# A change to a kernel

A Trainium2 kernel in raw Bass. Each change is traced through the code before it is run; then its result is given, and at the end why.

## The kernel

This version passes the check below. Parts that the changes do not touch are left out, as marked.

~~~python
from contextlib import ExitStack
import concourse.bass as bass
from concourse import mybir
fp32 = mybir.dt.float32
int32 = mybir.dt.int32
bf16 = mybir.dt.bfloat16
fp32r = mybir.dt.float32r
ALU = mybir.AluOpType
ACT = mybir.ActivationFunctionType
NP = 128
B, F, K = 2048, 26, 32
H = 128
ND = 16
N1, N2 = 512, 256
TILES = B // NP
Q = NP // K
GROUPS = NP // Q
HALF = GROUPS // 2
UNIT = 2
UNITS = GROUPS // UNIT
BANK = 512
HF = F // 2
def tri(r):
    return r * (r + 1) // 2
NPAIR = tri(HF)
CONST = NPAIR
FIELD0 = 96
ROWS = FIELD0 + HF
ONE = F
TS = F + 1
LOW = 64
UPPER = CONST + 1 - LOW
SMALL = 7
TALL = 10
P28, N28 = 0, HF - 1
NU_LAST, MU_SMALL, MU_TALL = 0, 1, 1 + SMALL
P1, N1S = P28 + N28, 4
CROSS = [(0, 4), (4, 7), (7, 10), (10, 13)]
ONE_UPPER = [(1, 3), (2, 3)]
NPACK = P1 + N1S
KP = 96 + UPPER
V_ONE, V_P1 = 0, 1
V_OTHER = V_P1 + N1S
V_OWN = V_OTHER + HF
V_P28 = V_OWN + HF - SMALL
NV = V_P28 + N28
PARTS = 3
SHORTS = 3
def short_fields(rows):
    return sorted(sorted(range(F), key=lambda f: rows[f])[:SHORTS])
def build(nc, dense_ctx, ids, short_ids, tables, W_top1, b_top1, W_top2, b_top2, W_top3, W1, b1, W2, b2, out):
    ctx = ExitStack()
    with ctx:
        def sb(name, shape, dt=fp32):
            return ctx.enter_context(nc.sbuf_tensor(name, shape, dt))
        def sem(name):
            return ctx.enter_context(nc.semaphore(name))
        SHORT = short_fields([table.shape[0] for table in tables])
        SHORT_ROWS = tables[SHORT[0]].shape[0]
        assert all(tables[f].shape[0] == SHORT_ROWS for f in SHORT)
        CHUNK = max(n for n in range(1, NP + 1) if SHORT_ROWS % n == 0)
        CHUNKS = SHORT_ROWS // CHUNK
        idx = [sb(f"idx{n}", [NP, F], int32) for n in range(2)]
        emb = [sb(f"emb{n}", [NP, F * K]) for n in range(2)]
        embT = [sb(f"embT{n}", [NP, F * GROUPS]) for n in range(2)]
        diag = sb("diag", [NP, GROUPS, Q, F + 1])
        PAIRS_SIZE, PACK_SIZE = 2 * HALF * 2 * ROWS, 2 * NPACK * NP
        work = sb("work", [NP, PAIRS_SIZE + PACK_SIZE])
        pairs = work[:, 0:PAIRS_SIZE].rearrange("p (n g c x) -> p n g c x", n=2, g=HALF, c=2)
        packs = work[:, PAIRS_SIZE:PAIRS_SIZE + PACK_SIZE].rearrange("p (n s b) -> p n s b", n=2, s=NPACK)
        t_area = sb("t_area", [NP, 2 * 2 * TS * NP])
        tsum = t_area[:, :].rearrange("p (n s b) -> p n s b", n=2, s=2 * TS)
        v = sb("v", [NP, NV, H])
        ident = sb("ident", [NP, NP])
        top1_hi, top1_lo = (sb(f"top1_{part}", [NP, 2, N1], fp32r) for part in ("hi", "lo"))
        top1d = sb("top1d", [3 * K, N1 + N2], fp32r)
        top2_hi, top2_lo = (sb(f"top2_{part}", [NP, N1 // NP, N2], fp32r) for part in ("hi", "lo"))
        top3 = sb("top3", [NP, N2])
        b2k = sb("b2k", [NP, 1])
        denseT = sb("denseT", [3 * K, B], fp32r)
        z_hi, z_lo = (sb(f"z_{part}", [NP, 2, 2, NP], fp32r) for part in ("hi", "lo"))
        h1_hi, h1_lo = (sb(f"h1_{part}", [NP, 2, N1], fp32r) for part in ("hi", "lo"))
        y = sb("y", [NP, TILES])
        yT = sb("yT", [TILES, NP])[:, :]
        zero = sb("zero", [NP, 1])
        table_parts = sb("table_parts", [CHUNK, SHORTS, CHUNKS, PARTS, K], bf16)
        ids_all = sb("ids_all", [CHUNK, SHORTS, NP], int32)
        ids_left = sb("ids_left", [CHUNK, SHORTS, NP], bf16)
        onehot = sb("onehot", [CHUNK, CHUNKS, SHORTS, NP], bf16)
        first_row_int, first_row = sb("first_row_int", [NP, 1], int32), sb("first_row", [NP, 1])
        moved = work[:, 0:F * F * HF].rearrange("p (c x y z) -> p c x y z", c=2, x=HF, y=F)
        assert F * F * HF <= PAIRS_SIZE + PACK_SIZE
        T_SIZE = 2 * TS * NP
        cut = [0, 0]
        def part_of_tsum(n, size):
            cut[n] += size
            assert cut[n] <= T_SIZE
            return t_area[:, n * T_SIZE + cut[n] - size:n * T_SIZE + cut[n]]
        w2raw = part_of_tsum(0, H * F).rearrange("p (i m) -> p i m", m=F)
        w1raw = part_of_tsum(0, F * F).rearrange("p (r c) -> p r c", c=F)
        w2T = part_of_tsum(1, F * H).rearrange("p (m h) -> p m h", h=H)
        w1p = part_of_tsum(1, 2 * (NPAIR + 1)).rearrange("p (c x) -> p c x", c=2)
        w1s = [part_of_tsum(1, F * HF).rearrange("p (y z) -> p y z", y=F) for c in range(2)]
        top1_raw = part_of_tsum(0, 2 * N1).rearrange("p (a n) -> p a n", a=2)
        extra0 = sb("extra0", [NP, F, NPAIR])
        raw_tables, raw_left = (part_of_tsum(0, SHORTS * CHUNKS * K)[0:CHUNK, :].rearrange("p (j c k) -> p j c k", j=SHORTS, c=CHUNKS)
                                for n in range(2))
        extra = [extra0[:, :, :], part_of_tsum(1, F * NPAIR).rearrange("p (y x) -> p y x", y=F)]
        dense, dense_hi, dense_lo = (v[:, s:s + TILES * K // H, :].rearrange("p s (t c) -> p (s t) c", c=K)
                                     for s in (0, 4, 8))
        top_raw = v[0:3 * K, 12:12 + (N1 + N2) // H, :].rearrange("p s h -> p (s h)")
        assert 12 + (N1 + N2) // H <= V_OWN
        assert F * F * HF <= PAIRS_SIZE + PACK_SIZE // 2
        top2_raw = packs[:, 1, 0:8, :].rearrange("p (a s) b -> p a (s b)", a=N1 // NP)
        dense_hiT, dense_loT = (packs[:, 1, s:s + TILES * K // NP, :].rearrange("p s (t c) -> p (s t) c", c=K)
                                for s in (8, 12))
        psum = ctx.enter_context(nc.psum_tensor("psum", [NP, 8, BANK], fp32))
        T_BANKS = 3
        z_ps, h2_ps, rows_ps = (psum[:, n, :] for n in (3, 6, 7))
        yT_ps = rows_ps
        h1_ps = psum[:, 4:6, :].rearrange("p c (a n b) -> p (c a) n b", n=2, b=NP)
        w1_in, w2_in, b1_in, b2_in = sem("w1_in"), sem("w2_in"), sem("b1_in"), sem("b2_in")
        dense_in, top_in = sem("dense_in"), sem("top_in")
        idx_in = [sem(f"idx_in{n}") for n in range(2)]
        gathered = [[sem(f"gathered{n}_{c}") for c in range(2)] for n in range(2)]
        short_in = sem("short_in")
        ids_in = sem("ids_in")
        rows_known = sem("rows_known")
        left_ready = sem("left_ready")
        onehot_ready = sem("onehot_ready")
        rows_full, rows_ready = sem("rows_full"), sem("rows_ready")
        ident_zero, ident_ready = sem("ident_zero"), sem("ident_ready")
        zero_ready, diag_zero = sem("zero_ready"), sem("diag_zero")
        v_zero, packs_zero = sem("v_zero"), sem("packs_zero")
        dense_pad = sem("dense_pad")
        dense_ready = sem("dense_ready")
        dve_own = sem("dve_own")
        sym_ready = sem("sym_ready")
        prep_full = sem("prep_full")
        prep_out = sem("prep_out")
        extra_ready = sem("extra_ready")
        consts_ready = sem("consts_ready")
        embT_ready, diag_ready = sem("embT_ready"), sem("diag_ready")
        pairs_ready = sem("pairs_ready")
        pieces_out, packs_ready = sem("pieces_out"), sem("packs_ready")
        t_full, t_out = sem("t_full"), sem("t_out")
        z_full, z_out = sem("z_full"), sem("z_out")
        h1_full, h1_out = sem("h1_full"), sem("h1_out")
        top1_in, top1_ready = sem("top1_in"), sem("top1_ready")
        top2_in, top2_ready = sem("top2_in"), sem("top2_ready")
        z_lo_ready, h1_lo_ready = sem("z_lo_ready"), sem("h1_lo_ready")
        h2_full, y_ready = sem("h2_full"), sem("y_ready")
        yT_full, yT_ready = sem("yT_full"), sem("yT_ready")
        stored = sem("stored")
        def rows_in(i, n, c):
            short = sum(f // HF == c for f in SHORT)
            return 16 * (HF - short) * (i + 1) + (16 * short if n == 0 else 0)
        w2T_jobs = [range(m, min(m + 4, F)) for m in range(0, F, 4)]
        v_jobs = [([("one", c, 0, CONST + 1 - c) for c in range(2)],
# ... lines 160 to 164 left out
        for c in range(2):
            for lo in range(0, HF, 4):
                hi = min(lo + 4, HF)
                at = (32 * 2 * c, V_P28 + lo) if lo < N28 else (32 * (2 * c + 1), V_P28 + NU_LAST)
                v_jobs.append(([("other", c, nu, CONST + 1) for nu in range(lo, hi)],
                               [(0, hi - lo, 0, LOW, LOW * c, V_OTHER + lo), (0, hi - lo, LOW, CONST + 1, *at)]))
            for lo in range(0, HF, 4):
                moves = []
                for mu in range(lo, min(lo + 4, HF)):
                    rows = tri(mu + 1)
                    if mu < SMALL:
                        moves.append((mu - lo, 1, 0, rows, 32 * (2 * c + 1), V_P28 + MU_SMALL + mu))
                        continue
                    moves.append((mu - lo, 1, 0, min(rows, LOW), LOW * c, V_OWN + mu - SMALL))
                    if mu >= TALL:
                        moves.append((mu - lo, 1, LOW, rows, 32 * (2 * c + 1), V_P28 + MU_TALL + mu - TALL))
                v_jobs.append(([("own", c, mu, tri(mu + 1)) for mu in range(lo, min(lo + 4, HF))], moves))
        AFTER_W2T = len(w2T_jobs)
        AFTER_MOVED = AFTER_W2T + F
        AFTER_V0 = AFTER_MOVED + (JOBS_W1 + len(v_jobs)) // 2
        PREPS = AFTER_MOVED + len(v_jobs)
        def prep_bank(n):
            return psum[:, 4 + n % 4, :]
        block = ctx.enter_context(nc.Block())
        @block.sync
        def _(eng):
            def load_idx(t, n):
                eng.dma_start(idx[n][:, :], ids[bass.ts(t, NP), :]).then_inc(idx_in[n], 16)
            def load_ids_all(t):
                src = short_ids[:, bass.ts(t, NP)].rearrange("(o j) b -> o j b", o=1)
                eng.dma_start(ids_all[:, :, :], src.broadcast_to([CHUNK, SHORTS, NP])).then_inc(ids_in, 16)
            load_idx(0, 0)
            load_idx(1, 1)
            eng.dma_start(w1raw.rearrange("p r c -> p (r c)"), W1.rearrange("h r c -> h (r c)")).then_inc(w1_in, 16)
            eng.dma_start(w2raw.rearrange("p i m -> p (i m)"), W2.rearrange("h i m -> h (i m)")).then_inc(w2_in, 16)
            for j in range(SHORTS):
                eng.dma_start(raw_tables[:, j].rearrange("p c k -> p (c k)"),
                              tables[SHORT[j]].rearrange("(p c) k -> p (c k)", c=CHUNKS)).then_inc(short_in, 16)
            load_ids_all(1)
            for c in range(2):
                eng.dma_start(w1p[:, c, NPAIR:NPAIR + 1], b1.rearrange("(h o) -> h o", o=1)).then_inc(b1_in, 16)
            eng.dma_start(b2k[:, :], b2.rearrange("(h o) -> h o", o=1)).then_inc(b2_in, 16)
            eng.wait_ge(dense_pad, 1)
            eng.dma_start(dense[:, :, 0:ND], dense_ctx.rearrange("(t p) c -> p t c", p=NP)).then_inc(dense_in, 16)
            eng.dma_start(top1_raw, W_top1[0:2 * H, :].rearrange("(a p) n -> p a n", p=NP)).then_inc(top1_in, 16)
            for at in (0, K, 2 * K):
                eng.dma_start(top_raw[at:at + ND, 0:N1], W_top1[2 * H:2 * H + ND, :]).then_inc(top_in, 16)
                eng.dma_start(top_raw[at + ND:at + ND + 1, N1:N1 + N2], b_top2.rearrange("(o n) -> o n", o=1)).then_inc(top_in, 16)
                eng.dma_start(top_raw[at + ND:at + ND + 1, 0:N1], b_top1.rearrange("(o n) -> o n", o=1)).then_inc(top_in, 16)
            eng.dma_start(top3[:, :], W_top3.rearrange("n o -> o n").broadcast_to([NP, N2])).then_inc(top_in, 16)
            eng.dma_start(top2_raw, W_top2.rearrange("(a p) n -> p a n", p=NP)).then_inc(top2_in, 16)
            def next_ids(i, n):
                t = 2 * i + n
                eng.wait_ge(embT_ready, 2 * t - 2)
                load_idx(t, n)
                load_ids_all(t)
            with eng.Fori(1, TILES // 2) as i:
                for n in range(2):
                    next_ids(i, n)
            eng.wait_ge(yT_ready, 1)
            eng.dma_start(out.rearrange("(t p) o -> t (p o)", p=NP), yT).then_inc(stored, 16)
            eng.wait_ge(stored, 16)
        LOADS_TOP = 10
        @block.gpsimd
        def _(eng):
            eng.memset(ident[:, :], 0.0).then_inc(ident_zero, 1)
            eng.wait_ge(ident_zero, 1)
            eng.affine_select(out=ident[:, :], in_=ident[:, :], compare_op=ALU.not_equal, fill=1.0, base=0,
                              pattern=[[-1, NP]], channel_multiplier=1).then_inc(ident_ready, 1)
            eng.iota(first_row_int[:, :], pattern=[[0, 1]], base=0, channel_multiplier=CHUNKS).then_inc(rows_known, 1)
            def gather(i, n):
                eng.wait_ge(idx_in[n], 16 * i + 16)
                eng.nop(nofuse=True)
                for f in range(F):
                    if f in SHORT and not (isinstance(i, int) and 2 * i + n == 0):
                        continue
                    eng.indirect_dma_start(
                        emb[n][:, f * K:(f + 1) * K], None, tables[f],
                        bass.IndirectOffsetOnAxis(ap=idx[n][:, f:f + 1], axis=0),
                    ).then_inc(gathered[n][f // HF], 16)
            gather(0, 0)
            gather(0, 1)
            with eng.Fori(1, TILES // 2) as i:
                for n in range(2):
                    eng.wait_ge(embT_ready, 2 * (2 * i + n - 1))
                    gather(i, n)
        @block.vector
        def _(eng):
            own = 0
            nc.vector.memset(zero[:, :], 0.0).then_inc(zero_ready, 1)
            nc.vector.memset(top_raw[:, :], 0.0)
            nc.vector.memset(dense, 1.0).then_inc(dense_pad, 1)
            eng.wait_ge(w1_in, 16)
            diagonal = w1raw.rearrange("p r c -> p (r c)")[:, 0:F * F:F + 1]
            nc.vector.tensor_scalar(diagonal, diagonal, 0.5, None, ALU.mult).then_inc(dve_own, 1)
            own += 1
            eng.wait_ge(dve_own, own)
            w1t = w1raw.rearrange("p r c -> p c r")
            for c in range(2):
                mine = slice(HF * c, HF * c + HF)
                for o in range(2):
                    rows = slice(HF * (c ^ o), HF * (c ^ o) + HF)
                    nc.vector.tensor_tensor(w1s[c][:, HF * o:HF * o + HF, :], w1raw[:, rows, mine],
                                            w1t[:, rows, mine], ALU.add)
                for r in range(HF):
                    rows, cols = HF * c + r, slice(HF * c, HF * c + r + 1)
                    last = nc.vector.tensor_tensor(w1p[:, c, tri(r):tri(r) + r + 1], w1raw[:, rows, cols],
                                                   w1t[:, rows, cols], ALU.add)
            last.then_inc(sym_ready, 1)
            eng.wait_ge(diag_zero, 1)
            for q in range(Q):
                part = slice(K * q, K * q + K)
                nc.vector.memset(diag[part, :, q, ONE], 1.0)
            eng.wait_ge(dense_in, 16)
            nc.vector.tensor_copy(dense_hi.bitcast(fp32r), dense).then_inc(dve_own, 1)
            own += 1
            eng.wait_ge(dve_own, own)
            nc.vector.tensor_tensor(dense_lo, dense, dense_hi, ALU.subtract)
            nc.vector.transpose(dense_hiT.rearrange("p t c -> p (t c)"), dense_hi.rearrange("p t c -> p (t c)"))\
                .then_inc(dve_own, 1)
            own += 1
            eng.wait_ge(dve_own, own)
            nc.vector.transpose(dense_loT.rearrange("p t c -> p (t c)"), dense_lo.rearrange("p t c -> p (t c)"))\
                .then_inc(dve_own, 1)
            own += 1
            eng.wait_ge(dve_own, own)
            eng.wait_ge(top_in, 16 * LOADS_TOP)
            nc.vector.tensor_copy(top1d[:, :], top_raw[:, :]).then_inc(dve_own, 1)
            own += 1
            eng.wait_ge(dve_own, own)
            nc.vector.tensor_tensor(top1d[K:2 * K, :], top_raw[K:2 * K, :], top1d[K:2 * K, :].bitcast(fp32), ALU.subtract)
            nc.vector.memset(v[:, V_P1:V_P1 + N1S, :], 0.0)
            eng.wait_ge(b2_in, 16)
            nc.vector.tensor_scalar(b2k[:, :], b2k[:, :], float(K), None, ALU.mult).then_inc(consts_ready, 1)
            def make_onehot(t):
                eng.wait_ge(ids_in, 16 * t)
                nc.vector.tensor_scalar(ids_left[:, :, :], ids_all[:, :, :], first_row[0:CHUNK, 0:1], None,
                                        ALU.subtract).then_inc(left_ready, 1)
                eng.wait_ge(left_ready, t)
                for c in range(CHUNKS):
                    last = nc.vector.tensor_scalar(onehot[:, c], ids_left[:, :, :], float(c), None, ALU.is_equal)
                last.then_inc(onehot_ready, 1)
            def make_rows(t, n):
                eng.wait_ge(rows_full, t)
                for j, f in enumerate(SHORT):
                    last = nc.vector.tensor_reduce(
                        emb[n][:, f * K:f * K + K],
                        rows_ps[:, j * PARTS * K:(j + 1) * PARTS * K].rearrange("p (a k) -> p k a", a=PARTS),
                        mybir.AxisListType.X, ALU.add)
                last.then_inc(rows_ready, 1)
            eng.wait_ge(rows_known, 1)
            nc.vector.tensor_copy(first_row[:, :], first_row_int[:, :])
            eng.wait_ge(short_in, 16 * SHORTS)
            rest = raw_tables
            for part in range(PARTS):
                nc.vector.tensor_copy(table_parts[:, :, :, part, :], rest).then_inc(dve_own, 1)
                own += 1
                eng.wait_ge(dve_own, own)
                if part + 1 < PARTS:
                    nc.vector.tensor_tensor(raw_left, rest, table_parts[:, :, :, part, :], ALU.subtract).then_inc(dve_own, 1)
                    own += 1
                    eng.wait_ge(dve_own, own)
                    rest = raw_left
            for c in range(2):
                eng.wait_ge(prep_out, AFTER_W2T + HF * (c + 1))
                for x in range(HF):
                    halves = moved[:, c, x, x:F, x]
                    last = nc.vector.tensor_scalar(halves, halves, 0.5, None, ALU.mult)
                last.then_inc(dve_own, 1)
                own += 1
                eng.wait_ge(dve_own, own)
                by_x = moved[:, c].rearrange("p x y z -> p y z x")
                for r in range(HF):
# ... lines 338 to 348 left out
            def split_top1():
                eng.wait_ge(top1_in, 16)
                nc.vector.tensor_copy(top1_hi[:, :, :], top1_raw).then_inc(dve_own, 1)
                eng.wait_ge(dve_own, own_top1)
                nc.vector.tensor_tensor(top1_lo[:, :, :], top1_raw, top1_hi[:, :, :].bitcast(fp32), ALU.subtract)\
                    .then_inc(top1_ready, 1)
            def split_top2():
                eng.wait_ge(top2_in, 16)
                nc.vector.tensor_copy(top2_hi[:, :, :], top2_raw).then_inc(dve_own, 1)
                eng.wait_ge(dve_own, own_top2)
                nc.vector.tensor_tensor(top2_lo[:, :, :], top2_raw, top2_hi[:, :, :].bitcast(fp32), ALU.subtract)\
                    .then_inc(top2_ready, 1)
            def zero_packs():
                nc.vector.memset(packs[:, 0, :, :], 0.0).then_inc(dve_own, 1)
                eng.wait_ge(dve_own, own_zeros)
            def lay_out_dense(at, src):
                dst = denseT[at:at + K, :].rearrange("p (t q g) -> p q t g", q=Q, g=GROUPS)
                for q in range(Q):
                    last = nc.vector.tensor_copy(dst[:, q], src[K * q:K * q + K, :, :])
                last.then_inc(dense_ready, 1)
            def pack(t, n):
                if not (isinstance(t, int) and t < 2):
                    eng.wait_ge(z_full, t - 1)
                eng.wait_ge(t_out, UNITS * t + UNITS)
                for c in range(2):
                    first, second = 32 * 2 * c, 32 * (2 * c + 1)
# ... lines 375 to 396 left out
            def z_low(t, n):
                eng.wait_ge(z_out, t + 1)
                nc.vector.tensor_tensor(z_lo[:, 0, n, :], z_ps[:, 0:NP], z_hi[:, 0, n, :].bitcast(fp32), ALU.subtract)
                nc.vector.scalar_tensor_tensor(z_lo[:, 1, n, :], z_ps[:, NP:2 * NP], b2k[:, 0:1],
                                               z_hi[:, 1, n, :].bitcast(fp32), ALU.add, ALU.subtract)\
                    .then_inc(z_lo_ready, 1)
            def h1_low(t, n):
                eng.wait_ge(h1_out, t + 1)
                nc.vector.scalar_tensor_tensor(h1_lo[:, n, :].rearrange("p (a b) -> p a b", b=NP), h1_ps[:, :, n, :], 0.0,
                                               h1_hi[:, n, :].bitcast(fp32).rearrange("p (a b) -> p a b", b=NP),
                                               ALU.max, ALU.subtract).then_inc(h1_lo_ready, 1)
            def make_y(t):
                eng.wait_ge(h2_full, t + 1)
                nc.vector.scalar_tensor_tensor(h2_ps[:, 0:N2], h2_ps[:, 0:N2], 0.0, top3[:, :], ALU.max, ALU.mult,
                                               accum_out=y[:, bass.ds(t, 1)]).then_inc(y_ready, 1)
            def tile(t, i, n):
                if not (isinstance(t, int) and t < 1):
                    eng.wait_ge(rows_ready, t)
                e = embT[n][:, :].rearrange("p (m g) -> p g m", g=GROUPS)
                for c in range(2):
                    eng.wait_ge(gathered[n][c], rows_in(i, n, c))
                    if c == 0 and not (isinstance(t, int) and t < 2):
                        eng.wait_ge(diag_ready, 2 * t - 2)
                    nc.vector.transpose(embT[n][:, c * HF * K:(c + 1) * HF * K], emb[n][:, c * HF * K:(c + 1) * HF * K])\
                        .then_inc(embT_ready, 1)
                eng.wait_ge(embT_ready, 2 * t + 2)
                for half in range(2):
                    if not (isinstance(t, int) and t < 1):
                        eng.wait_ge(t_full, UNITS * t - UNITS + (UNITS // 2) * (half + 1))
                    g = slice(HALF * half, HALF * half + HALF)
                    for c in range(2):
                        for r in range(HF):
                            f = HF * c + r
                            last = nc.vector.tensor_tensor(pairs[:, half, :, c, tri(r):tri(r) + r + 1], e[:, g, HF * c:f + 1],
                                                           e[:, g, f:f + 1].broadcast_to([NP, HALF, r + 1]), ALU.mult)
                        if c == 0:
                            nc.vector.tensor_copy(pairs[:, half, :, 0, FIELD0:ROWS], e[:, g, 0:HF])
                        else:
                            last.then_inc(pairs_ready, 1)
                known = isinstance(t, int)
                if known and t == 0:
                    split_top1()
                    split_top2()
                    zero_packs()
                    for at, src in ((0, dense_hiT), (K, dense_hiT), (2 * K, dense_loT)):
                        lay_out_dense(at, src)
                if not known or t >= 2:
                    z_low(t - 2, n)
                if not known or t >= 4:
                    make_y(t - 4)
                if not known or t >= 1:
                    pack(t - 1, 1 - n)
                if known and t == 1:
                    eng.wait_ge(packs_zero, 1)
                if not known or t >= 3:
                    h1_low(t - 3, 1 - n)
                if not isinstance(t, int) or t + 1 < TILES:
                    make_rows(t + 1, 1 - n)
                if not isinstance(t, int) or t + 2 < TILES:
                    make_onehot(t + 2)
            make_onehot(1)
            for t in range(4):
                tile(t, t // 2, t % 2)
            with eng.Fori(2, TILES // 2 - 1) as i:
                for n in range(2):
                    tile(2 * i + n, i, n)
            for t in range(TILES - 2, TILES):
# ... lines 464 to 468 left out
            make_y(TILES - 3)
            z_low(TILES - 1, 1)
            for t in range(TILES - 2, TILES):
                h1_low(t, t % 2)
            for t in range(TILES - 2, TILES):
                make_y(t)
            eng.wait_ge(yT_full, 1)
            nc.vector.tensor_copy(yT, yT_ps[0:TILES, 0:NP]).then_inc(yT_ready, 1)
        @block.scalar
        def _(eng):
            eng.wait_ge(zero_ready, 1)
            nc.scalar.copy(diag[:, :, :, :].rearrange("p g q m -> p (g q m)"),
                           zero[:, :].broadcast_to([NP, GROUPS * Q * (F + 1)])).then_inc(diag_zero, 1)
            nc.scalar.copy(v[:, V_OWN:NV, :].rearrange("p s h -> p (s h)"), zero[:, :].broadcast_to([NP, (NV - V_OWN) * H]))\
                .then_inc(v_zero, 1)
            for n, ms in enumerate(w2T_jobs):
                eng.wait_ge(prep_full, n + 1)
                nc.scalar.copy(w2T[:, ms[0]:ms[-1] + 1, :].rearrange("p m h -> p (m h)"),
                               prep_bank(n)[:, 0:len(ms) * H]).then_inc(prep_out, 1)
            for x in range(F):
                n = AFTER_W2T + x
                eng.wait_ge(prep_full, n + 1)
                nc.scalar.copy(moved[:, x // HF, x % HF, x % HF:F, :].rearrange("p y z -> p (y z)"),
                               prep_bank(n)[:, 0:(F - x % HF) * HF]).then_inc(prep_out, 1)
            def v_out(lo, hi):
                for n in range(lo, hi):
                    eng.wait_ge(prep_full, n + 1)
                    for a, count, row, end, at, s in v_jobs[n - AFTER_MOVED][1]:
                        last = nc.scalar.copy(v[at:at + end - row, s:s + count, :],
                                              prep_bank(n)[row:end, a * H:(a + count) * H].rearrange("p (s h) -> p s h", h=H))
                    last.then_inc(prep_out, 1)
            def fill_diag(t, n, half, quadrants=range(Q)):
                eng.wait_ge(embT_ready, 2 * t + 2)
                if not (isinstance(t, int) and t < 1):
                    eng.wait_ge(t_full, UNITS * t - UNITS + (UNITS // 2) * (half + 1))
                g = slice(HALF * half, HALF * half + HALF)
                for q in quadrants:
                    part = slice(K * q, K * q + K)
                    last = nc.scalar.copy(diag[part, g, q, 0:F],
                                          embT[n][part, :].rearrange("p (m g) -> p g m", g=GROUPS)[:, g, :])
                if Q - 1 in quadrants:
                    last.then_inc(diag_ready, 1)
            def unit_out(t, n, u):
                if u == 0 and isinstance(t, int) and t == 0:
                    eng.wait_ge(top1_ready, 1)
                if u == 0 and not (isinstance(t, int) and t < 2):
                    eng.wait_ge(z_full, t - 1)
                    eng.wait_ge(packs_ready, t - 1)
                eng.wait_ge(t_full, UNITS * t + u + 1)
                src = psum[0:ROWS, u % T_BANKS, :].rearrange("p (b c) -> p b c", b=UNIT)
                src = src[:, :, 0:Q * 2 * TS].rearrange("p g (q s) -> p g q s", q=Q)
                dst = tsum[0:ROWS, n].rearrange("p s (q g) -> p g q s", q=Q)[:, UNIT * u:UNIT * u + UNIT]
                nc.scalar.copy(dst, src).then_inc(t_out, 1)
            def z_move(t, i, n):
                if not (isinstance(i, int) and i < 1):
                    eng.wait_ge(h1_full, i)
                eng.wait_ge(z_full, t + 1)
                nc.scalar.copy(z_hi[:, 0, n, :], z_ps[:, 0:NP])
                nc.scalar.activation(z_hi[:, 1, n, :], z_ps[:, NP:2 * NP], ACT.Identity, bias=b2k[:, 0:1]).then_inc(z_out, 1)
            def h1_move(t, i, n):
                if not (isinstance(t, int) and t < 2):
                    eng.wait_ge(h2_full, t - 1)
                eng.wait_ge(h1_full, i + 1)
                if n == 1:
                    eng.wait_ge(h1_lo_ready, t)
                nc.scalar.activation(h1_hi[:, n, :].rearrange("p (a b) -> p a b", b=NP), h1_ps[:, :, n, :],
                                     ACT.Relu).then_inc(h1_out, 1)
# ... lines 536 to 577 left out
        def _(eng):
            def free_bank(n):
                if n >= 4:
                    eng.wait_ge(prep_out, n - 3)
            eng.wait_ge(ident_ready, 1)
            eng.wait_ge(w2_in, 16)
            for n, ms in enumerate(w2T_jobs):
                free_bank(n)
                for a, m in enumerate(ms):
                    last = nc.tensor.transpose(prep_bank(n)[:, a * H:(a + 1) * H], w2raw[:, :, m], ident[:, :])
                last.then_inc(prep_full, 1)
            eng.wait_ge(sym_ready, 1)
            for x in range(F):
                n = AFTER_W2T + x
                eng.wait_ge(prep_out, max(n - 3, x // 4 + 1))
                nc.tensor.matmul(prep_bank(n)[:, 0:(F - x % HF) * HF], w2T[:, x, :],
                                 w1s[x // HF][:, x % HF:F, :].rearrange("p y z -> p (y z)"),
                                 start=True, stop=True).then_inc(prep_full, 1)
            def make_v():
                eng.wait_ge(b1_in, 32)
                for n, (columns, _) in enumerate(v_jobs, AFTER_MOVED):
# ... lines 599 to 601 left out
                    if n == AFTER_V0:
                        eng.wait_ge(extra_ready, 2)
                    for a, (what, c, third, rows) in enumerate(columns):
                        dst = prep_bank(n)[0:rows, a * H:(a + 1) * H]
                        if what == "one":
                            last = nc.tensor.matmul(dst, w1p[:, c, 0:rows], ident[:, :], start=True, stop=True)
                        elif what == "cross":
                            last = nc.tensor.matmul(dst, w1s[c][:, HF + third, 0:rows], ident[:, :], start=True, stop=True)
                        else:
                            y_local = third + HF * (what == "other")
                            m = HF * c + third if what == "own" else HF * (1 - c) + third
                            nc.tensor.matmul(dst, w1p[:, c, 0:rows], w2T[:, m, :], start=True, stop=False)
                            pr = min(rows, NPAIR)
                            last = nc.tensor.matmul(prep_bank(n)[0:pr, a * H:(a + 1) * H], extra[c][:, y_local, 0:pr],
                                                    ident[:, :], start=False, stop=True)
                    last.then_inc(prep_full, 1)
            def t_units(t, n, half):
                eng.wait_ge(pairs_ready, 2 * t + half + 1)
                eng.wait_ge(diag_ready, 2 * t + half + 1)
                for u in range(half * UNITS // 2, (half + 1) * UNITS // 2):
                    if u == 1 and (not isinstance(t, int) or t + 1 < TILES):
                        short_rows(t + 1)
                    before = u - T_BANKS if u >= T_BANKS else max(w for w in range(UNITS) if w % T_BANKS == u) - UNITS
                    if not (isinstance(t, int) and UNITS * t + before < 0):
                        eng.wait_ge(t_out, UNITS * t + before + 1)
                    for j in range(UNIT):
                        g = UNIT * u + j
# ... lines 629 to 631 left out
                        for c in range(2):
                            last = nc.tensor.matmul(dst[:, :, c * TS:(c + 1) * TS], pairs[:, half, g % HALF, c, :],
                                                    diag[:, g, :, :], start=True, stop=True)
                    last.then_inc(t_full, 1)
            def cin(t, n):
                eng.wait_ge(packs_ready, t + 1)
                if isinstance(t, int) and t == 0:
                    eng.wait_ge(prep_out, PREPS)
                else:
# ... lines 641 to 652 left out
            def short_rows(t):
                eng.wait_ge(onehot_ready, t)
                if isinstance(t, int) and t == 1:
                    eng.wait_ge(prep_out, PREPS)
                else:
                    eng.wait_ge(rows_ready, t - 1)
                for j in range(SHORTS):
                    for c in range(CHUNKS):
                        last = nc.tensor.matmul(rows_ps[:, j * PARTS * K:(j + 1) * PARTS * K], onehot[:, c, j, :],
                                                table_parts[:, j, c].rearrange("p a k -> p (a k)"),
                                                start=(c == 0), stop=(c == CHUNKS - 1))
                last.then_inc(rows_full, 1)
            def layer1(i):
                if isinstance(i, int) and i == 0:
                    eng.wait_ge(dense_ready, 3)
                    eng.wait_ge(top1_ready, 1)
                else:
                    eng.wait_ge(h1_lo_ready, 2 * i)
                eng.wait_ge(z_out, 2 * i + 2)
                for a in range(N1 // NP):
                    dst = h1_ps[:, a, :, :].rearrange("p n b -> p (n b)")
                    cols = slice(a * NP, (a + 1) * NP)
                    nc.tensor.matmul(dst, top1d[:, cols], denseT[:, bass.ts(i, 2 * NP)], start=True, stop=False)
                    for top1, z in ((top1_hi, z_hi), (top1_lo, z_hi), (top1_hi, z_lo)):
                        if a == 0 and z is z_lo:
                            eng.wait_ge(z_lo_ready, 2 * i + 2)
                        for s in range(2):
                            last = nc.tensor.matmul(dst, top1[:, s, cols], z[:, s, :, :].rearrange("p n b -> p (n b)"),
                                                    start=False, stop=(z is z_lo and s == 1))
                last.then_inc(h1_full, 1)
            def layer2(t, n):
                eng.wait_ge(h1_out, t + 1)
                if isinstance(t, int) and t == 0:
                    eng.wait_ge(top2_ready, 1)
                else:
                    eng.wait_ge(y_ready, t)
                dst = h2_ps[:, 0:N2]
                nc.tensor.matmul(dst, denseT[:, 0:NP], top1d[:, N1:N1 + N2], start=True, stop=False)
                for h1, top2 in ((h1_hi, top2_hi), (h1_hi, top2_lo), (h1_lo, top2_hi)):
                    if h1 is h1_lo:
                        eng.wait_ge(h1_lo_ready, t + 1)
                    for s in range(N1 // NP):
                        last = nc.tensor.matmul(dst, h1[:, n, s * NP:(s + 1) * NP], top2[:, s, :], start=False,
                                                stop=(h1 is h1_lo and s == N1 // NP - 1))
                last.then_inc(h2_full, 1)
            def step(t, i, n):
# ... lines 699 to 705 left out
                if not known or 3 <= t < TILES:
                    layer2(t - 3, 1 - n)
                if not known or t >= 1:
                    cin(t - 1, 1 - n)
                if known and t == TILES - 1:
                    layer2(t - 2, 1)
            eng.wait_ge(consts_ready, 1)
            eng.wait_ge(top_in, 16 * LOADS_TOP)
            make_v()
            for t in range(4):
                step(t, t // 2, t % 2)
            with eng.Fori(2, TILES // 2 - 1) as i:
                for n in range(2):
                    step(2 * i + n, i, n)
            for t in range(TILES - 2, TILES + 1):
                step(t, t // 2, t % 2)
            layer1(TILES // 2 - 1)
            for n in range(2):
                layer2(TILES - 2 + n, n)
            eng.wait_ge(y_ready, TILES)
            nc.tensor.transpose(yT_ps[0:TILES, 0:NP], y[:, :], ident[:, :]).then_inc(yT_full, 1)
def kernel(**inputs):
    import numpy as np
    import concourse.bacc as bacc
    from concourse.bass_utils import run_bass_kernel_spmd
    nc = bacc.Bacc("TRN2", target_bir_lowering=False, num_devices=1)
    arrays = {}
    def dram(name):
        a = np.ascontiguousarray(inputs[name])
        arrays[f"in_{name}"] = a
        return nc.dram_tensor(f"in_{name}", a.shape, mybir.dt.from_np(a.dtype), kind="ExternalInput").ap()
    out = nc.dram_tensor("out_y", (B, 1), fp32, kind="ExternalOutput").ap()
    rows = [inputs[f"tbl_{f}"].shape[0] for f in range(F)]
    inputs["short_ids"] = np.asarray(inputs["ids"])[:, short_fields(rows)].T
    build(nc, dram("dense_ctx"), dram("ids"), dram("short_ids"), [dram(f"tbl_{f}") for f in range(F)],
          dram("W_top1"), dram("b_top1"), dram("W_top2"), dram("b_top2"), dram("W_top3"),
          dram("L0_rec_W1"), dram("L0_rec_b1"), dram("L0_rec_W2"), dram("L0_rec_b2"), out)
    r = run_bass_kernel_spmd(nc, [arrays], core_ids=[0])
    return r.results[0]["out_y"]
~~~

## The check

Each version is built for the chip and then run in the instruction-level simulator with its race detector on. The run must end, and the outputs must be finite and agree with the reference within bounds. A version can fail by a data race, a semaphore race, a deadlock, NaN or inf, wrong values, a read of memory that it has not written, or a refusal by the build. The simulator fills memory that was never written with NaN and refuses most reads of bytes that still belong to an earlier tile.

## Change 1, to the kernel above

~~~diff
--- before.py
+++ after.py
@@ -45,7 +45,7 @@
 V_P28 = V_OWN + HF - SMALL
 NV = V_P28 + N28
 PARTS = 3
-SHORTS = 3
+SHORTS = 5
 def short_fields(rows):
     return sorted(sorted(range(F), key=lambda f: rows[f])[:SHORTS])
 def build(nc, dense_ctx, ids, short_ids, tables, W_top1, b_top1, W_top2, b_top2, W_top3, W1, b1, W2, b2, out):
@@ -60,7 +60,7 @@
         assert all(tables[f].shape[0] == SHORT_ROWS for f in SHORT)
         CHUNK = max(n for n in range(1, NP + 1) if SHORT_ROWS % n == 0)
         CHUNKS = SHORT_ROWS // CHUNK
-        idx = [sb(f"idx{n}", [NP, F], int32) for n in range(2)]
+        idx = sb("idx", [NP, TILES * F], int32)
         emb = [sb(f"emb{n}", [NP, F * K]) for n in range(2)]
         embT = [sb(f"embT{n}", [NP, F * GROUPS]) for n in range(2)]
         diag = sb("diag", [NP, GROUPS, Q, F + 1])
@@ -81,12 +81,12 @@
         z_hi, z_lo = (sb(f"z_{part}", [NP, 2, 2, NP], fp32r) for part in ("hi", "lo"))
         h1_hi, h1_lo = (sb(f"h1_{part}", [NP, 2, N1], fp32r) for part in ("hi", "lo"))
         y = sb("y", [NP, TILES])
-        yT = sb("yT", [TILES, NP])[:, :]
         zero = sb("zero", [NP, 1])
         table_parts = sb("table_parts", [CHUNK, SHORTS, CHUNKS, PARTS, K], bf16)
         ids_all = sb("ids_all", [CHUNK, SHORTS, NP], int32)
         ids_left = sb("ids_left", [CHUNK, SHORTS, NP], bf16)
-        onehot = sb("onehot", [CHUNK, CHUNKS, SHORTS, NP], bf16)
+        onehot_area = sb("onehot", [NP, CHUNKS * SHORTS * NP], bf16)
+        onehot = onehot_area[0:CHUNK, :].rearrange("p (c j b) -> p c j b", c=CHUNKS, j=SHORTS)
         first_row_int, first_row = sb("first_row_int", [NP, 1], int32), sb("first_row", [NP, 1])
         moved = work[:, 0:F * F * HF].rearrange("p (c x y z) -> p c x y z", c=2, x=HF, y=F)
         assert F * F * HF <= PAIRS_SIZE + PACK_SIZE
@@ -102,10 +102,13 @@
         w1p = part_of_tsum(1, 2 * (NPAIR + 1)).rearrange("p (c x) -> p c x", c=2)
         w1s = [part_of_tsum(1, F * HF).rearrange("p (y z) -> p y z", y=F) for c in range(2)]
         top1_raw = part_of_tsum(0, 2 * N1).rearrange("p (a n) -> p a n", a=2)
-        extra0 = sb("extra0", [NP, F, NPAIR])
-        raw_tables, raw_left = (part_of_tsum(0, SHORTS * CHUNKS * K)[0:CHUNK, :].rearrange("p (j c k) -> p j c k", j=SHORTS, c=CHUNKS)
-                                for n in range(2))
-        extra = [extra0[:, :, :], part_of_tsum(1, F * NPAIR).rearrange("p (y x) -> p y x", y=F)]
+        raw_tables = part_of_tsum(0, SHORTS * CHUNKS * K)[0:CHUNK, :].rearrange("p (j c k) -> p j c k", j=SHORTS, c=CHUNKS)
+        onehot_words = onehot_area[:, :].bitcast(fp32)
+        raw_left = onehot_words[0:CHUNK, 0:SHORTS * CHUNKS * K]
+        raw_left = raw_left.rearrange("p (j c k) -> p j c k", j=SHORTS, c=CHUNKS)
+        extra = [onehot_words[:, 0:F * NPAIR].rearrange("p (y x) -> p y x", y=F),
+                 part_of_tsum(1, F * NPAIR).rearrange("p (y x) -> p y x", y=F)]
+        dense_raw = part_of_tsum(1, TILES * ND).rearrange("p (t c) -> p t c", c=ND)
         dense, dense_hi, dense_lo = (v[:, s:s + TILES * K // H, :].rearrange("p s (t c) -> p (s t) c", c=K)
                                      for s in (0, 4, 8))
         top_raw = v[0:3 * K, 12:12 + (N1 + N2) // H, :].rearrange("p s h -> p (s h)")
@@ -117,11 +120,10 @@
         psum = ctx.enter_context(nc.psum_tensor("psum", [NP, 8, BANK], fp32))
         T_BANKS = 3
         z_ps, h2_ps, rows_ps = (psum[:, n, :] for n in (3, 6, 7))
-        yT_ps = rows_ps
         h1_ps = psum[:, 4:6, :].rearrange("p c (a n b) -> p (c a) n b", n=2, b=NP)
         w1_in, w2_in, b1_in, b2_in = sem("w1_in"), sem("w2_in"), sem("b1_in"), sem("b2_in")
         dense_in, top_in = sem("dense_in"), sem("top_in")
-        idx_in = [sem(f"idx_in{n}") for n in range(2)]
+        idx_in = sem("idx_in")
         gathered = [[sem(f"gathered{n}_{c}") for c in range(2)] for n in range(2)]
         short_in = sem("short_in")
         ids_in = sem("ids_in")
@@ -132,7 +134,7 @@
         ident_zero, ident_ready = sem("ident_zero"), sem("ident_ready")
         zero_ready, diag_zero = sem("zero_ready"), sem("diag_zero")
         v_zero, packs_zero = sem("v_zero"), sem("packs_zero")
-        dense_pad = sem("dense_pad")
+        top_zero = sem("top_zero")
         dense_ready = sem("dense_ready")
         dve_own = sem("dve_own")
         sym_ready = sem("sym_ready")
@@ -150,7 +152,6 @@
         top2_in, top2_ready = sem("top2_in"), sem("top2_ready")
         z_lo_ready, h1_lo_ready = sem("z_lo_ready"), sem("h1_lo_ready")
         h2_full, y_ready = sem("h2_full"), sem("y_ready")
-        yT_full, yT_ready = sem("yT_full"), sem("yT_ready")
         stored = sem("stored")
         def rows_in(i, n, c):
             short = sum(f // HF == c for f in SHORT)
@@ -188,13 +189,10 @@
         block = ctx.enter_context(nc.Block())
         @block.sync
         def _(eng):
-            def load_idx(t, n):
-                eng.dma_start(idx[n][:, :], ids[bass.ts(t, NP), :]).then_inc(idx_in[n], 16)
             def load_ids_all(t):
                 src = short_ids[:, bass.ts(t, NP)].rearrange("(o j) b -> o j b", o=1)
                 eng.dma_start(ids_all[:, :, :], src.broadcast_to([CHUNK, SHORTS, NP])).then_inc(ids_in, 16)
-            load_idx(0, 0)
-            load_idx(1, 1)
+            eng.dma_start(idx[:, :], ids.rearrange("(p t) f -> p (t f)", p=NP)).then_inc(idx_in, 16)
             eng.dma_start(w1raw.rearrange("p r c -> p (r c)"), W1.rearrange("h r c -> h (r c)")).then_inc(w1_in, 16)
             eng.dma_start(w2raw.rearrange("p i m -> p (i m)"), W2.rearrange("h i m -> h (i m)")).then_inc(w2_in, 16)
             for j in range(SHORTS):
@@ -204,25 +202,21 @@
             for c in range(2):
                 eng.dma_start(w1p[:, c, NPAIR:NPAIR + 1], b1.rearrange("(h o) -> h o", o=1)).then_inc(b1_in, 16)
             eng.dma_start(b2k[:, :], b2.rearrange("(h o) -> h o", o=1)).then_inc(b2_in, 16)
-            eng.wait_ge(dense_pad, 1)
-            eng.dma_start(dense[:, :, 0:ND], dense_ctx.rearrange("(t p) c -> p t c", p=NP)).then_inc(dense_in, 16)
+            eng.dma_start(dense_raw.rearrange("p t c -> p (t c)"), dense_ctx.rearrange("(p t) c -> p (t c)", p=NP))\
+                .then_inc(dense_in, 16)
             eng.dma_start(top1_raw, W_top1[0:2 * H, :].rearrange("(a p) n -> p a n", p=NP)).then_inc(top1_in, 16)
+            eng.wait_ge(top_zero, 1)
             for at in (0, K, 2 * K):
                 eng.dma_start(top_raw[at:at + ND, 0:N1], W_top1[2 * H:2 * H + ND, :]).then_inc(top_in, 16)
                 eng.dma_start(top_raw[at + ND:at + ND + 1, N1:N1 + N2], b_top2.rearrange("(o n) -> o n", o=1)).then_inc(top_in, 16)
                 eng.dma_start(top_raw[at + ND:at + ND + 1, 0:N1], b_top1.rearrange("(o n) -> o n", o=1)).then_inc(top_in, 16)
             eng.dma_start(top3[:, :], W_top3.rearrange("n o -> o n").broadcast_to([NP, N2])).then_inc(top_in, 16)
             eng.dma_start(top2_raw, W_top2.rearrange("(a p) n -> p a n", p=NP)).then_inc(top2_in, 16)
-            def next_ids(i, n):
-                t = 2 * i + n
-                eng.wait_ge(embT_ready, 2 * t - 2)
-                load_idx(t, n)
+            for t in range(2, TILES):
+                eng.wait_ge(left_ready, t - 1)
                 load_ids_all(t)
-            with eng.Fori(1, TILES // 2) as i:
-                for n in range(2):
-                    next_ids(i, n)
-            eng.wait_ge(yT_ready, 1)
-            eng.dma_start(out.rearrange("(t p) o -> t (p o)", p=NP), yT).then_inc(stored, 16)
+            eng.wait_ge(y_ready, TILES)
+            eng.dma_start(out.rearrange("(p t) o -> p (t o)", p=NP), y[:, :]).then_inc(stored, 16)
             eng.wait_ge(stored, 16)
         LOADS_TOP = 10
         @block.gpsimd
@@ -232,28 +226,29 @@
             eng.affine_select(out=ident[:, :], in_=ident[:, :], compare_op=ALU.not_equal, fill=1.0, base=0,
                               pattern=[[-1, NP]], channel_multiplier=1).then_inc(ident_ready, 1)
             eng.iota(first_row_int[:, :], pattern=[[0, 1]], base=0, channel_multiplier=CHUNKS).then_inc(rows_known, 1)
-            def gather(i, n):
-                eng.wait_ge(idx_in[n], 16 * i + 16)
-                eng.nop(nofuse=True)
+            def gather(t):
+                n = t % 2
                 for f in range(F):
-                    if f in SHORT and not (isinstance(i, int) and 2 * i + n == 0):
+                    if f in SHORT and t > 0:
                         continue
                     eng.indirect_dma_start(
                         emb[n][:, f * K:(f + 1) * K], None, tables[f],
-                        bass.IndirectOffsetOnAxis(ap=idx[n][:, f:f + 1], axis=0),
+                        bass.IndirectOffsetOnAxis(ap=idx[:, t * F + f:t * F + f + 1], axis=0),
                     ).then_inc(gathered[n][f // HF], 16)
-            gather(0, 0)
-            gather(0, 1)
-            with eng.Fori(1, TILES // 2) as i:
-                for n in range(2):
-                    eng.wait_ge(embT_ready, 2 * (2 * i + n - 1))
-                    gather(i, n)
+            eng.wait_ge(idx_in, 16)
+            eng.nop(nofuse=True)
+            for t in range(TILES):
+                if t >= 2:
+                    eng.wait_ge(embT_ready, 2 * (t - 1))
+                    eng.nop(nofuse=True)
+                gather(t)
         @block.vector
         def _(eng):
             own = 0
             nc.vector.memset(zero[:, :], 0.0).then_inc(zero_ready, 1)
-            nc.vector.memset(top_raw[:, :], 0.0)
-            nc.vector.memset(dense, 1.0).then_inc(dense_pad, 1)
+            nc.vector.memset(top_raw[:, :], 0.0).then_inc(top_zero, 1)
+            nc.vector.memset(dense, 1.0).then_inc(dve_own, 1)
+            own += 1
             eng.wait_ge(w1_in, 16)
             diagonal = w1raw.rearrange("p r c -> p (r c)")[:, 0:F * F:F + 1]
             nc.vector.tensor_scalar(diagonal, diagonal, 0.5, None, ALU.mult).then_inc(dve_own, 1)
@@ -276,6 +271,9 @@
                 part = slice(K * q, K * q + K)
                 nc.vector.memset(diag[part, :, q, ONE], 1.0)
             eng.wait_ge(dense_in, 16)
+            nc.vector.tensor_copy(dense[:, :, 0:ND], dense_raw).then_inc(dve_own, 1)
+            own += 1
+            eng.wait_ge(dve_own, own)
             nc.vector.tensor_copy(dense_hi.bitcast(fp32r), dense).then_inc(dve_own, 1)
             own += 1
             eng.wait_ge(dve_own, own)
@@ -435,6 +433,8 @@
                             last.then_inc(pairs_ready, 1)
                 known = isinstance(t, int)
                 if known and t == 0:
+                    eng.wait_ge(prep_full, AFTER_V0)
+                    make_onehot(1)
                     split_top1()
                     split_top2()
                     zero_packs()
@@ -454,7 +454,6 @@
                     make_rows(t + 1, 1 - n)
                 if not isinstance(t, int) or t + 2 < TILES:
                     make_onehot(t + 2)
-            make_onehot(1)
             for t in range(4):
                 tile(t, t // 2, t % 2)
             with eng.Fori(2, TILES // 2 - 1) as i:
@@ -472,8 +471,6 @@
                 h1_low(t, t % 2)
             for t in range(TILES - 2, TILES):
                 make_y(t)
-            eng.wait_ge(yT_full, 1)
-            nc.vector.tensor_copy(yT, yT_ps[0:TILES, 0:NP]).then_inc(yT_ready, 1)
         @block.scalar
         def _(eng):
             eng.wait_ge(zero_ready, 1)
@@ -619,7 +616,8 @@
                 eng.wait_ge(pairs_ready, 2 * t + half + 1)
                 eng.wait_ge(diag_ready, 2 * t + half + 1)
                 for u in range(half * UNITS // 2, (half + 1) * UNITS // 2):
-                    if u == 1 and (not isinstance(t, int) or t + 1 < TILES):
+                    early = UNITS // 2 + 1 if isinstance(t, int) and t == 0 else 1
+                    if u == early and (not isinstance(t, int) or t + 1 < TILES):
                         short_rows(t + 1)
                     before = u - T_BANKS if u >= T_BANKS else max(w for w in range(UNITS) if w % T_BANKS == u) - UNITS
                     if not (isinstance(t, int) and UNITS * t + before < 0):
@@ -722,8 +720,6 @@
             layer1(TILES // 2 - 1)
             for n in range(2):
                 layer2(TILES - 2 + n, n)
-            eng.wait_ge(y_ready, TILES)
-            nc.tensor.transpose(yT_ps[0:TILES, 0:NP], y[:, :], ident[:, :]).then_inc(yT_full, 1)
 def kernel(**inputs):
     import numpy as np
     import concourse.bacc as bacc
@@ -736,7 +732,8 @@
         return nc.dram_tensor(f"in_{name}", a.shape, mybir.dt.from_np(a.dtype), kind="ExternalInput").ap()
     out = nc.dram_tensor("out_y", (B, 1), fp32, kind="ExternalOutput").ap()
     rows = [inputs[f"tbl_{f}"].shape[0] for f in range(F)]
-    inputs["short_ids"] = np.asarray(inputs["ids"])[:, short_fields(rows)].T
+    by_tile = np.asarray(inputs["ids"])[:, short_fields(rows)].reshape(NP, TILES, SHORTS)
+    inputs["short_ids"] = by_tile.transpose(2, 1, 0).reshape(SHORTS, B)
     build(nc, dram("dense_ctx"), dram("ids"), dram("short_ids"), [dram(f"tbl_{f}") for f in range(F)],
           dram("W_top1"), dram("b_top1"), dram("W_top2"), dram("b_top2"), dram("W_top3"),
           dram("L0_rec_W1"), dram("L0_rec_b1"), dram("L0_rec_W2"), dram("L0_rec_b2"), out)
~~~

### Trace

1. Hunks in order.
 - `SHORTS` goes from 3 to 5. `idx` becomes one [128, 416] int32 buffer.
 - `yT` is removed. `onehot` becomes a view of `onehot_area`.
 - `extra0` is removed: `extra[0]` and `raw_left` now lie in `onehot_words`. `dense_raw` is cut from `t_area` half 1.
 - `yT_ps`, `yT_full` and `yT_ready` go. `idx_in` becomes one semaphore, and `dense_pad` becomes `top_zero`.
 - Sync has one id load, a reordered dense load, an unrolled `load_ids_all` gated on `left_ready`, and a direct store of `y`.
 - Gpsimd gathers are unrolled over 16 tiles.
 - Vector gains a dense copy, and `make_onehot(1)` moves into tile 0 behind `prep_full`.
 - Tensor issues `short_rows(1)` at u = 9 of tile 0, and the final transpose goes. The host permutes `short_ids`.

2. Sizes. Does `t_area` still hold its cuts? T_SIZE = 2·27·128 = 6912 words. `SHORT_ROWS` is not printed. `extra[0]` needs F·NPAIR = 26·91 = 2366 words, and `onehot_words` has CHUNKS·5·64, so CHUNKS of 8 gives 2560 and suffices; 8 is assumed below (1000 rows as 125·8, for example). Half 0: 3328 + 676 + 1024 + 1280 = 6308. Half 1: 3328 + 184 + 338·2 + 2366 + 256 = 6810. Both fit, and `raw_left` needs 1280 of 2560.

3. SBUF in bytes per partition, with CHUNKS 8: emb 6656, embT 6656, diag 13824, work 44288, t_area 55296, v 18432, ident 512, top1 8192, top1d 3072, top2 8192, top3 1024, denseT 8192, z 4096, h1 8192, table_parts 7680, ids_all 2560, ids_left 1280, onehot 10240, idx 1664, small ones about 80. The sum is 210128. The Trainium skill's SBUF page gives about 208 KiB usable, 212992, so roughly 2.8 KB remain. Net growth is only 184 bytes.

4. PSUM. `rows_ps` uses 5·96 = 480 of 512 columns. `short_rows` has j outside and c inside, so each start/stop group ends before the next `start=(c == 0)`. By the skill's PSUM page that start clears bits, not data, so five finished groups can share the bank.

5. Row order. `ids` as "(p t) f" puts row 16p+t at partition p, tile t. The host's `reshape(NP, TILES, SHORTS)` then `transpose(2, 1, 0)` puts the same id at column 128t+p. Dense uses "(p t) c" and the output "(p t) o" with `y[:, t]`. All four agree, and the gather offset column t·26+f matches.

6. Gathers. Tile 0 fetches all 26 fields, later tiles 21. `rows_in` for n = 0, i = 0: 16(13−short)+16·short = 208 per half, as issued. For n = 1 it is 16(13−short)(i+1). At t = 2 the wait is `embT_ready` ≥ 2, meaning both transposes of tile 0 are done; at t = 9 it is 16, at t = 15 it is 28. Each is tile t−2 complete, so neither `emb` nor the count of `gathered` runs ahead. `idx` is never overwritten, so the removed reload needs no guard.

7. `ids_all`. Load t waits `left_ready` ≥ t−1, which is the completed read by `make_onehot(t-1)`. For t = 2 that is 1, for t = 15 it is 14. `make_onehot(t)` waits 16t on `ids_in`, and only one such load is in flight at a time. No wait can be met by a different load's increments.

8. Dense. The memset increments `dve_own` to 1, and the diagonal brings it to 2 and waits 2, so the memset is complete. `dense_in` covers `dense_raw`; the copy then increments and waits before `dense_hi` reads. `dense_raw` is overwritten only by `unit_out` of tile 1, whose `t_full` needs pairs from the vector engine much later. `top_raw` loads wait `top_zero`, incremented by the memset of that buffer. `top1_raw`, now ahead of that wait, lies in other bytes.

9. Does `raw_left` collide with `extra[0]`? The last copy of the split increments `dve_own` and waits before the loop that prepares `extra` begins. The actual writes to `extra` are in left-out lines; the surrounding program order places them after that wait.

10. Does `make_onehot(1)` overwrite `extra[0]` too early? Tensor reads it in the c = 0 "other" and "own" jobs. Each c adds 4 + 4 = 8 jobs, so len(v_jobs) = JOBS_W1 + 16, taking JOBS_W1 as the count of jobs before that loop. AFTER_V0 is then AFTER_MOVED + JOBS_W1 + 8, exactly the end of c = 0. `prep_full` rises by one on each job's last matmul, and the TensorE page states that matmuls complete in program order. `eng.wait_ge(prep_full, AFTER_V0)` therefore covers every such read.

11. Can that wait deadlock? By then the vector engine has passed `consts_ready`, the preparation of both `extra` halves and tile 0's transposes and pairs. `make_v` needs `consts_ready`, both `extra` halves and the scalar's `prep_out`. `unit_out(0, ., 0)` waits `top1_ready`, which now follows the new wait; but it also waits `t_full`, and `step` follows `make_v`, which cannot end without `prep_out` near PREPS−4, beyond AFTER_V0. So that wait makes no cycle. The scalar's own order is in left-out lines.

12. The moved `short_rows(1)`. The vector's tile 0 ends in `make_rows(1)`, waiting `rows_full` 1. Tensor reaches u = 9 after u = 8, which needs `t_out` ≥ 6. The scalar supplies these once `top1_ready` is out, before `make_rows`. `fill_diag(1, half 0)` needs `embT_ready` 4, which needs `make_rows(1)`; a cycle would require the scalar to place it before its unit 5. It also needs `t_full` ≥ 8, so a position after half the units is natural, but that line is left out. Bank 7 is guarded by `prep_out` PREPS.

13. Later onehots. `make_onehot(2)` follows `make_rows(1)`, which waited `rows_full` 1, so tensor has finished reading. At t = 1, early is 1 and `short_rows(2)` waits `onehot_ready` 2 and `rows_ready` 1, both from tile 0. At t = 15, t+1 < TILES is false and nothing is issued.

14. Removed tail. The yT path took with it waits on `y_ready`, `yT_full` and `yT_ready`. Sync now waits `y_ready` ≥ 16, incremented by each instruction writing a column of `y`, and stores 64 bytes per partition.

15. Legality. The size-changing bitcast has an even, contiguous bf16 row of 5120 elements, becoming 2560 words. The assertion that five short tables have equal rows depends on sizes not printed. Neither gives a visible refusal.

16. Weighing. No printed line leads to a failure. The riskiest new access is `make_onehot(1)` over `extra[0]`, closed by the wait on `prep_full` at AFTER_V0. Remaining risk lies in the unseen scalar order around tile 0 and in the table sizes. The forecast is a pass.

Verdict before the run: it passes the check (chance of passing: 82 in 100).

### Result

The version passed the check. It also gave the right result on a Trainium2 chip.

## Why change 1 passed

A near version failed with a semaphore race:

~~~text
SemaphoreRace: DVE (I-1413) waits for semaphore $112 ids_in >= 16, which can be met by SP (I-60) (incremented it to 16) and also by SP (I-79) (incremented it to 32): on hardware the wait may pass after either.
~~~

From that version to this one:

~~~diff
--- before.py
+++ after.py
@@ -214,5 +214,5 @@
             eng.dma_start(top2_raw, W_top2.rearrange("(a p) n -> p a n", p=NP)).then_inc(top2_in, 16)
             for t in range(2, TILES):
-                eng.wait_ge(embT_ready, 2 * t - 2)
+                eng.wait_ge(left_ready, t - 1)
                 load_ids_all(t)
             eng.wait_ge(y_ready, TILES)
~~~

The easiest place to break is the single `ids_all` buffer with its cumulative `ids_in` count. The change moves `make_onehot(1)` from before tile 0 to after its transposes and pairs, behind `eng.wait_ge(prep_full, AFTER_V0)`. The near version kept `eng.wait_ge(embT_ready, 2 * t - 2)`. For t = 2 that is 2, met by tile 0's two transposes, which now precede `make_onehot(1)`. Sync could then issue load 2 while `ids_in >= 16` was still ahead on the vector engine. This fits the message: the wait can be met at 16 by one SP load or at 32 by the next. From the code, load 2 could also overwrite tile 1's ids before they are read (not run).

In the original kernel the same `embT_ready` wait was safe, because `make_onehot(1)` stood before `tile(0, ...)` on the vector queue. Here `eng.wait_ge(left_ready, t - 1)` restores the order. `left_ready` rises when the `tensor_scalar` that reads `ids_all` completes, after the wait of 16(t−1). At t = 3 the old bound 4 would still follow `make_onehot(2)`, which ends tile 0, so only t = 2 was exposed. The rule behind the message: increments that the wait does not count must be ordered after the wait, or after the increments that it counted; in the near version load 2 was ordered after neither.

The trace in hindsight. The forecast was right, and step 7 decided it: `left_ready` ≥ t−1 orders load t after the wait and read of `make_onehot(t-1)`. The trace did not set this against the old `embT_ready` bound, which the moved call had made unsafe. Recounted, the 210128 bytes, the cuts of 6308 and 6810 words, the `prep_full` bound and the `t_out` ≥ 6 bound all hold. One phrase is wrong: step 12 has the vector's tile 0 end in `make_rows(1)`, but `make_onehot(2)` follows it there, as step 13 says; the argument does not rest on the phrase. Steps 2, 3 and 15 assumed table sizes that are not printed; steps 9, 10, 11 and 12 leaned on left-out lines. The result settles those doubts for this version: it built, the run ended, and no race was reported.

To carry over. When the consumer of a reused buffer is moved later on its engine, check whether the producer's reload is gated by a signal from an instruction the consumer used to precede. The gate should come from the consumer's own completed read, as `left_ready` does here.
